# Input loads split into three parts per tile with one semaphore each, and output chunk boundaries redrawn, in a pairwise field-product kernel

A Trainium2 kernel in raw Bass, reviewed for correctness before it was run.

## The reference

~~~python
import numpy as np
import jax
import jax.numpy as jnp
def _softmax(x, axis=-1):
    return jax.nn.softmax(x, axis=axis)
def _gelu(x):
    return jax.nn.gelu(x, approximate=True)
def _silu(x):
    return jax.nn.silu(x)
def _sigmoid(x):
    return jax.nn.sigmoid(x)
def _layernorm(x, axis=-1, eps=1e-05):
    m = jnp.mean(x, axis=axis, keepdims=True)
    v = jnp.var(x, axis=axis, keepdims=True)
    return (x - m) / jnp.sqrt(v + eps)
def _scatter_add(tgt, idx, src, axis=0):
    return tgt.at[idx].add(src)
def _segment_sum(src, seg, n):
    return jax.ops.segment_sum(src, seg, n)
kernel_name = 'mk_rec_standalone_d1_rec_r8_303928'
def setup_inputs(seed: int=0):
    np.random.seed(seed)
    _w = jnp.asarray
    def _rec_inputs():
        import jax
        import jax.numpy as jnp
        _rk = jax.random.key(seed)
        r_inputs = -0.000154849 + 1.00019 * jax.random.normal(jax.random.fold_in(_rk, 1), (512, 40, 64), jnp.float32)
        return r_inputs
    r_inputs = _rec_inputs()
    def _L0_rec_setup():
        import jax, jax.numpy as jnp
        import numpy as np
        FIELD_NUM = 40
        EMBED_DIM = 64
        BATCH = 256
        _I, _J = np.triu_indices(FIELD_NUM, k=1)
        PAIR_I = jnp.asarray(_I)
        PAIR_J = jnp.asarray(_J)
        key = jax.random.key(seed)
        k1, k2 = jax.random.split(key)
        inputs = jax.random.normal(k1, (BATCH, FIELD_NUM, EMBED_DIM), dtype=jnp.float32)
        w = jax.random.normal(k2, (EMBED_DIM, EMBED_DIM), dtype=jnp.float32) * (1.0 / EMBED_DIM) ** 0.5
        return {'inputs': inputs, 'w': w}
    _L0_rec_all = _L0_rec_setup()
    _L0_rec_in = {k: v for k, v in _L0_rec_all.items() if k in ('w',)}
    del _L0_rec_all
    return {'r_inputs': r_inputs, 'L0_rec_w': _L0_rec_in['w']}
def reference(r_inputs, L0_rec_w):
    import jax
    import jax.numpy as jnp
    def _L0_rec_ref(inputs, w):
        import jax, jax.numpy as jnp
        import numpy as np
        FIELD_NUM = 40
        EMBED_DIM = 64
        BATCH = 256
        _I, _J = np.triu_indices(FIELD_NUM, k=1)
        PAIR_I = jnp.asarray(_I)
        PAIR_J = jnp.asarray(_J)
        xw = jnp.einsum('bfd,de->bfe', inputs, w)
        p = xw[:, PAIR_I, :] * inputs[:, PAIR_J, :]
        B = inputs.shape[0]
        return p.reshape(B, -1)
    y = _L0_rec_ref(r_inputs, L0_rec_w)
    return y
_drawn_inputs = setup_inputs
def setup_inputs(seed=0):
    import zlib
    import numpy as np
    out = dict(_drawn_inputs(seed))
    spreads = {}
    factors = {}
    for name, (base, spread) in spreads.items():
        noise = np.random.default_rng([zlib.crc32(name.encode()), seed]).standard_normal(out[name].shape)
        drawn = base * np.exp(spread * noise) if base else spread * noise
        out[name] = jnp.asarray(drawn.astype(out[name].dtype))
    for name, factor in factors.items():
        out[name] = (out[name] * factor).astype(out[name].dtype)
    return out
~~~

## The kernel before

This version passed the check below.

~~~python
from contextlib import ExitStack
import concourse.bass as bass
from concourse import mybir
F32 = mybir.dt.float32
ALU = mybir.AluOpType
P = 128
BANK = 512
PAIR = 2
GROUP = 4
HIGH_GROUPS = 2
DMA_DONE = 16
HALVES = 2
SLOTS = 8
CHUNK_FIRST = [32, 30, 27, 24, 21, 18, 16, 14, 12, 10, 8, 6, 4, 2, 1, 0]
def rec_pair_products(nc: bass.Bass, x: bass.AP, w: bass.AP, out: bass.AP):
    batch, fields, dim = x.shape
    tiles = batch // P
    groups = fields // GROUP
    row = fields * dim
    rounds = tiles // HALVES
    assert batch == rounds * HALVES * P and fields == groups * GROUP and PAIR * dim == P
    def pair_start(i):
        return i * (fields - 1) - i * (i - 1) // 2
    chunk_end = [fields - 1] + CHUNK_FIRST[:-1]
    chunks = list(zip(CHUNK_FIRST, chunk_end))
    chunk_pairs = [pair_start(end) - pair_start(first) for first, end in chunks]
    slot_pairs = max(chunk_pairs)
    uses = len(chunks) // SLOTS
    assert len(chunks) == uses * SLOTS and CHUNK_FIRST[-1] == 0
    x_rows = x.rearrange("b f d -> b (f d)")
    high = (groups - HIGH_GROUPS) * GROUP * dim
    with ExitStack() as ctx:
        def sbuf(name, shape):
            return ctx.enter_context(nc.sbuf_tensor(name, shape, F32))
        def psum(name, shape):
            return ctx.enter_context(nc.psum_tensor(name, shape, F32))
        def sem(name):
            return ctx.enter_context(nc.semaphore(name))
        ident = sbuf("ident", [P, P])
        w_twice = sbuf("w_twice", [P, dim])
        x_sb = sbuf("x_sb", [P, HALVES, row])
        xw_sb = sbuf("xw_sb", [P, HALVES, row])
        xT_sb = sbuf("xT_sb", [P, 2, GROUP // PAIR, P])
        products = sbuf("products", [P, SLOTS, slot_pairs * dim])
        xT_ps = [psum(f"xT_ps{n}", [P, GROUP // PAIR, P]) for n in range(2)]
        xw_ps = [psum(f"xw_ps{n}", [P, PAIR, BANK]) for n in range(2)]
        ident_zeroed = sem("ident_zeroed")
        ident_ready = sem("ident_ready")
        w_landed = [sem("w_landed0"), sem("w_landed1")]
        x_high_landed = [sem(f"x_high_landed{h}") for h in range(HALVES)]
        x_low_landed = [sem(f"x_low_landed{h}") for h in range(HALVES)]
        turned = sem("turned")
        turned_copied = sem("turned_copied")
        projected = sem("projected")
        xw_ready = sem("xw_ready")
        chunk_ready = sem("chunk_ready")
        slot_free = [sem(f"slot_free{s}") for s in range(SLOTS)]
        block = ctx.enter_context(nc.Block())
        def load_x_high(eng, t, half):
            eng.dma_start(x_sb[:, half, high:row],
                          x_rows[bass.ds(t * P, P), high:row]).then_inc(x_high_landed[half], DMA_DONE)
        def load_x_low(eng, t, half):
            eng.dma_start(x_sb[:, half, 0:high],
                          x_rows[bass.ds(t * P, P), 0:high]).then_inc(x_low_landed[half], DMA_DONE)
        @block.sync
        def _(sp):
            def store_tile(t):
                for c, (first, end) in enumerate(chunks):
                    slot = c % SLOTS
                    sp.wait_ge(chunk_ready, t * len(chunks) + (c + 1))
                    sp.nop(nofuse=True)
                    sp.dma_start(out[bass.ds(t * P, P), pair_start(first) * dim:pair_start(end) * dim],
                                 products[:, slot, 0:chunk_pairs[c] * dim]).then_inc(slot_free[slot], DMA_DONE)
            for h, landed in enumerate(w_landed):
                sp.dma_start(w_twice[h * dim:(h + 1) * dim, :], w).then_inc(landed, DMA_DONE)
            load_x_low(sp, 0, 0)
            load_x_high(sp, 1, 1)
            load_x_low(sp, 1, 1)
            with sp.Fori(0, rounds - 1) as r:
                for half in range(HALVES):
                    store_tile(r * HALVES + half)
                    load_x_high(sp, r * HALVES + (half + HALVES), half)
                    load_x_low(sp, r * HALVES + (half + HALVES), half)
            with sp.Fori(tiles - HALVES, tiles) as t:
                store_tile(t)
            for slot in range(SLOTS):
                sp.wait_ge(slot_free[slot], DMA_DONE * (uses * tiles + 1))
        @block.gpsimd
        def _(pool):
            nc.gpsimd.memset(ident[:, :], 0.0).then_inc(ident_zeroed, 1)
            pool.wait_ge(ident_zeroed, 1)
            nc.gpsimd.affine_select(out=ident[:, :], in_=ident[:, :], compare_op=ALU.not_equal, fill=1.0, base=0,
                                    pattern=[[-1, P]], channel_multiplier=1).then_inc(ident_ready, 1)
        @block.tensor
        def _(pe):
            def turn(half, n):
                g = groups - 1 - n
                for k in range(GROUP // PAIR):
                    at = (g * GROUP + k * PAIR) * dim
                    last = nc.tensor.transpose(xT_ps[n % 2][:, k, :], x_sb[:, half, at:at + P], ident[:, :])
                last.then_inc(turned, 1)
            def project(t, n):
                pe.wait_ge(turned_copied, t * groups + (n + 1))
                for f in range(GROUP):
                    pair, side = divmod(f, PAIR)
                    d_rows = slice(side * dim, (side + 1) * dim)
                    last = nc.tensor.matmul(xw_ps[n % 2][:, side, pair * dim:(pair + 1) * dim],
                                            xT_sb[d_rows, n % 2, pair, :], w_twice[d_rows, :], start=True, stop=True)
                last.then_inc(projected, 1)
            pe.wait_ge(ident_ready, 1)
            for landed in w_landed:
                pe.wait_ge(landed, DMA_DONE)
            with pe.Fori(0, rounds) as r:
                for half in range(HALVES):
                    t = r * HALVES + half
                    pe.wait_ge(x_high_landed[half], r * DMA_DONE + DMA_DONE)
                    for n in range(HIGH_GROUPS):
                        turn(half, n)
                    for n in range(HIGH_GROUPS):
                        project(t, n)
                    pe.wait_ge(x_low_landed[half], r * DMA_DONE + DMA_DONE)
                    turn(half, HIGH_GROUPS)
                    for n in range(HIGH_GROUPS, groups):
                        if n + 1 < groups:
                            turn(half, n + 1)
                        project(t, n)
        @block.scalar
        def _(act):
            def copy_turned(t, n):
                act.wait_ge(turned, t * groups + (n + 1))
                nc.scalar.copy(xT_sb[:, n % 2, :, :], xT_ps[n % 2][:, :, :]).then_inc(turned_copied, 1)
            def copy_projected(t, half, n):
                g = groups - 1 - n
                act.wait_ge(projected, t * groups + (n + 1))
                nc.scalar.copy(
                    xw_sb[:, half, g * GROUP * dim:(g + 1) * GROUP * dim].rearrange(
                        "p (pair side e) -> p side pair e", side=PAIR, e=dim),
                    xw_ps[n % 2][:, :, 0:GROUP // PAIR * dim].rearrange(
                        "p side (pair e) -> p side pair e", e=dim)).then_inc(xw_ready, 1)
            load_x_high(act, 0, 0)
            with act.Fori(0, rounds) as r:
                for half in range(HALVES):
                    t = r * HALVES + half
                    for n in range(HIGH_GROUPS):
                        copy_turned(t, n)
                    for n in range(HIGH_GROUPS):
                        copy_projected(t, half, n)
                    copy_turned(t, HIGH_GROUPS)
                    for n in range(HIGH_GROUPS, groups):
                        if n + 1 < groups:
                            copy_turned(t, n + 1)
                        copy_projected(t, half, n)
        @block.vector
        def _(dve):
            for slot in range(SLOTS):
                dve.sem_inc(slot_free[slot], DMA_DONE)
            with dve.Fori(0, rounds) as r:
                for half in range(HALVES):
                    t = r * HALVES + half
                    for c, (first, end) in enumerate(chunks):
                        slot = c % SLOTS
                        dve.wait_ge(slot_free[slot], t * (DMA_DONE * uses) + DMA_DONE * (c // SLOTS + 1))
                        for i in reversed(range(first, end)):
                            if i == fields - 2 or i % GROUP == GROUP - 1:
                                dve.wait_ge(xw_ready, t * groups + (groups - i // GROUP))
                            later = fields - 1 - i
                            at = (pair_start(i) - pair_start(first)) * dim
                            last = nc.vector.tensor_tensor(
                                products[:, slot, at:at + later * dim].rearrange("p (j e) -> p j e", e=dim),
                                xw_sb[:, half, i * dim:(i + 1) * dim].unsqueeze(1).to_broadcast([P, later, dim]),
                                x_sb[:, half, (i + 1) * dim:row].rearrange("p (j e) -> p j e", e=dim), ALU.mult)
                        last.then_inc(chunk_ready, 1)
def kernel(r_inputs, L0_rec_w):
    import numpy as np
    import concourse.bacc as bacc
    from concourse.bass_utils import run_bass_kernel_spmd
    batch, fields, dim = r_inputs.shape
    arrays = {
        "x_dram": np.ascontiguousarray(r_inputs),
        "w_dram": np.ascontiguousarray(L0_rec_w),
    }
    nc = bacc.Bacc("TRN2", target_bir_lowering=False, num_devices=1)
    ins = [nc.dram_tensor(name, a.shape, F32, kind="ExternalInput").ap() for name, a in arrays.items()]
    out_shape = (batch, fields * (fields - 1) // 2 * dim)
    out = nc.dram_tensor("out_dram", out_shape, F32, kind="ExternalOutput").ap()
    rec_pair_products(nc, *ins, out)
    return run_bass_kernel_spmd(nc, [arrays], core_ids=[0]).results[0]["out_dram"]
~~~

## The change

The change aims to start computing sooner on each batch tile. The old two-part load of `x` becomes three parts, the highest four fields, the next four and the remaining 32, so the first transpose waits for only 1 KiB per partition. Each part has its own semaphore per half, and `turn` waits on a part when it reaches that part's first group. The early chunk boundaries in `CHUNK_FIRST` are redrawn while the number of chunks and the slot size stay the same.

~~~diff
--- before.py
+++ after.py
@@ -6,13 +6,13 @@
 P = 128
 BANK = 512
 PAIR = 2
 GROUP = 4
-HIGH_GROUPS = 2
+PART_GROUPS = [1, 1, 8]
 DMA_DONE = 16
 HALVES = 2
 SLOTS = 8
-CHUNK_FIRST = [32, 30, 27, 24, 21, 18, 16, 14, 12, 10, 8, 6, 4, 2, 1, 0]
+CHUNK_FIRST = [32, 29, 26, 23, 20, 18, 16, 14, 12, 10, 8, 6, 4, 2, 1, 0]
 def rec_pair_products(nc: bass.Bass, x: bass.AP, w: bass.AP, out: bass.AP):
     batch, fields, dim = x.shape
     tiles = batch // P
     groups = fields // GROUP
@@ -27,9 +27,10 @@
     slot_pairs = max(chunk_pairs)
     uses = len(chunks) // SLOTS
     assert len(chunks) == uses * SLOTS and CHUNK_FIRST[-1] == 0
     x_rows = x.rearrange("b f d -> b (f d)")
-    high = (groups - HIGH_GROUPS) * GROUP * dim
+    part_first = [sum(PART_GROUPS[:part]) for part in range(len(PART_GROUPS))]
+    assert sum(PART_GROUPS) == groups
     with ExitStack() as ctx:
         def sbuf(name, shape):
             return ctx.enter_context(nc.sbuf_tensor(name, shape, F32))
         def psum(name, shape):
@@ -46,23 +47,21 @@
         xw_ps = [psum(f"xw_ps{n}", [P, PAIR, BANK]) for n in range(2)]
         ident_zeroed = sem("ident_zeroed")
         ident_ready = sem("ident_ready")
         w_landed = [sem("w_landed0"), sem("w_landed1")]
-        x_high_landed = [sem(f"x_high_landed{h}") for h in range(HALVES)]
-        x_low_landed = [sem(f"x_low_landed{h}") for h in range(HALVES)]
+        x_landed = [[sem(f"x_landed{half}_{part}") for part in range(len(PART_GROUPS))] for half in range(HALVES)]
         turned = sem("turned")
         turned_copied = sem("turned_copied")
         projected = sem("projected")
         xw_ready = sem("xw_ready")
         chunk_ready = sem("chunk_ready")
         slot_free = [sem(f"slot_free{s}") for s in range(SLOTS)]
         block = ctx.enter_context(nc.Block())
-        def load_x_high(eng, t, half):
-            eng.dma_start(x_sb[:, half, high:row],
-                          x_rows[bass.ds(t * P, P), high:row]).then_inc(x_high_landed[half], DMA_DONE)
-        def load_x_low(eng, t, half):
-            eng.dma_start(x_sb[:, half, 0:high],
-                          x_rows[bass.ds(t * P, P), 0:high]).then_inc(x_low_landed[half], DMA_DONE)
+        def load_x(eng, t, half, part):
+            end = row - part_first[part] * GROUP * dim
+            begin = end - PART_GROUPS[part] * GROUP * dim
+            eng.dma_start(x_sb[:, half, begin:end],
+                          x_rows[bass.ds(t * P, P), begin:end]).then_inc(x_landed[half][part], DMA_DONE)
         @block.sync
         def _(sp):
             def store_tile(t):
                 for c, (first, end) in enumerate(chunks):
@@ -72,16 +71,17 @@
                     sp.dma_start(out[bass.ds(t * P, P), pair_start(first) * dim:pair_start(end) * dim],
                                  products[:, slot, 0:chunk_pairs[c] * dim]).then_inc(slot_free[slot], DMA_DONE)
             for h, landed in enumerate(w_landed):
                 sp.dma_start(w_twice[h * dim:(h + 1) * dim, :], w).then_inc(landed, DMA_DONE)
-            load_x_low(sp, 0, 0)
-            load_x_high(sp, 1, 1)
-            load_x_low(sp, 1, 1)
+            for part in range(1, len(PART_GROUPS)):
+                load_x(sp, 0, 0, part)
+            for part in range(len(PART_GROUPS)):
+                load_x(sp, 1, 1, part)
             with sp.Fori(0, rounds - 1) as r:
                 for half in range(HALVES):
                     store_tile(r * HALVES + half)
-                    load_x_high(sp, r * HALVES + (half + HALVES), half)
-                    load_x_low(sp, r * HALVES + (half + HALVES), half)
+                    for part in range(len(PART_GROUPS)):
+                        load_x(sp, r * HALVES + (half + HALVES), half, part)
             with sp.Fori(tiles - HALVES, tiles) as t:
                 store_tile(t)
             for slot in range(SLOTS):
                 sp.wait_ge(slot_free[slot], DMA_DONE * (uses * tiles + 1))
@@ -92,9 +92,11 @@
             nc.gpsimd.affine_select(out=ident[:, :], in_=ident[:, :], compare_op=ALU.not_equal, fill=1.0, base=0,
                                     pattern=[[-1, P]], channel_multiplier=1).then_inc(ident_ready, 1)
         @block.tensor
         def _(pe):
-            def turn(half, n):
+            def turn(r, half, n):
+                if n in part_first:
+                    pe.wait_ge(x_landed[half][part_first.index(n)], r * DMA_DONE + DMA_DONE)
                 g = groups - 1 - n
                 for k in range(GROUP // PAIR):
                     at = (g * GROUP + k * PAIR) * dim
                     last = nc.tensor.transpose(xT_ps[n % 2][:, k, :], x_sb[:, half, at:at + P], ident[:, :])
@@ -112,18 +114,16 @@
                 pe.wait_ge(landed, DMA_DONE)
             with pe.Fori(0, rounds) as r:
                 for half in range(HALVES):
                     t = r * HALVES + half
-                    pe.wait_ge(x_high_landed[half], r * DMA_DONE + DMA_DONE)
-                    for n in range(HIGH_GROUPS):
-                        turn(half, n)
-                    for n in range(HIGH_GROUPS):
-                        project(t, n)
-                    pe.wait_ge(x_low_landed[half], r * DMA_DONE + DMA_DONE)
-                    turn(half, HIGH_GROUPS)
-                    for n in range(HIGH_GROUPS, groups):
+                    turn(r, half, 0)
+                    turn(r, half, 1)
+                    project(t, 0)
+                    project(t, 1)
+                    turn(r, half, 2)
+                    for n in range(2, groups):
                         if n + 1 < groups:
-                            turn(half, n + 1)
+                            turn(r, half, n + 1)
                         project(t, n)
         @block.scalar
         def _(act):
             def copy_turned(t, n):
@@ -136,18 +136,18 @@
                     xw_sb[:, half, g * GROUP * dim:(g + 1) * GROUP * dim].rearrange(
                         "p (pair side e) -> p side pair e", side=PAIR, e=dim),
                     xw_ps[n % 2][:, :, 0:GROUP // PAIR * dim].rearrange(
                         "p side (pair e) -> p side pair e", e=dim)).then_inc(xw_ready, 1)
-            load_x_high(act, 0, 0)
+            load_x(act, 0, 0, 0)
             with act.Fori(0, rounds) as r:
                 for half in range(HALVES):
                     t = r * HALVES + half
-                    for n in range(HIGH_GROUPS):
-                        copy_turned(t, n)
-                    for n in range(HIGH_GROUPS):
-                        copy_projected(t, half, n)
-                    copy_turned(t, HIGH_GROUPS)
-                    for n in range(HIGH_GROUPS, groups):
+                    copy_turned(t, 0)
+                    copy_turned(t, 1)
+                    copy_projected(t, half, 0)
+                    copy_projected(t, half, 1)
+                    copy_turned(t, 2)
+                    for n in range(2, groups):
                         if n + 1 < groups:
                             copy_turned(t, n + 1)
                         copy_projected(t, half, n)
         @block.vector
~~~

## The check

The check is the build for the chip, then a run in the instruction-level simulator with its race detector on. The run must end, and the outputs must be finite and agree with the reference within bounds. The ways it can end:

A. it passes
B. a data race: two accesses to the same memory (SBUF, PSUM or DRAM) that nothing orders, a PSUM bank conflict among them
C. a semaphore race: a wait that different increments can meet, or an increment or clear that is not ordered with a wait and can change what the wait sees
D. deadlock or hang: instructions wait on each other for ever, whether the build finds the cycle, the simulator stops, or the run times out
E. NaN or inf turns up in an output or on the way
F. wrong values: finite, but they differ from the reference by more than the check allows
G. a read of memory that was never written or still holds another tile's data, or an access out of bounds
H. the build refuses the kernel: no space, an operand or instruction that the hardware rules do not allow, or a check of the builder such as low-precision accumulation
I. the chip stops the program with an error

## The review, before the run

Sizes: `tiles` = 4, `rounds` = 2, `groups` = 10, `row` = 2560.

**Part bounds against the groups read.** `part_first` is [0, 1, 2]. `load_x` gives part 0 columns 2304–2560, part 1 2048–2304 and part 2 0–2048. `turn` with n=0 reads g=9 (2304–2560), n=1 reads g=8 (2048–2304), and n=2..9 read 0–2048. The wait under `if n in part_first` therefore falls before the first read of every part. The three parts cover the row with no gap or overlap.

**`x_landed` counts.** Each of the six semaphores gets one DMA per round. Tile 0 part 0 comes from `load_x(act, 0, 0, 0)`, tile 0 parts 1 and 2 and all of tile 1 from the SP prologue, and tiles 2 and 3 from the single trip of `Fori(0, rounds - 1)`. The totals are 16 then 32, against waits of `r * DMA_DONE + DMA_DONE` = 16 and 32. The second load is issued only after `store_tile(t)` has waited for the tile's last chunk, which follows PE's wait on the first load. Two loads never fill one semaphore together.

**Overwriting `x_sb`.** Before reloading a half, SP has seen `chunk_ready` = 16(t+1). DVE's last `xw_ready` wait in a tile is at i=3, for t·10+10. That follows ACT's last copy and PE's `project(t, 9)`, and so every transpose of the tile. DVE and PE have both finished reading the half.

**DVE's reads of `x_sb`.** DVE never waits on `x_landed`. It is ordered through PE's wait, `turned`, `turned_copied`, `projected` and `xw_ready`. Row i reads only fields above i, which lie in groups whose `xw_ready` count has already been met.

**Overwriting `xw_sb`.** ACT writes tile t+2 only after its load has landed, and that load was issued after DVE finished tile t. This is safe.

**PSUM and `xT_sb`.** PE's order is still turn 0, turn 1, project 0, project 1, turn 2, then turn n+1 before project n.
- `xT_ps`: turn 2 follows project 0's wait on `turned_copied`, and turn 4 follows project 2's. The next tile's turn 0 follows project 9.
- `xw_ps`: project n waits for `copy_turned` n. In ACT's in-order queue that comes after `copy_projected` n−2.
- `xT_sb`: `copy_turned` n waits for turn n, which PE issues after project n−2.

The only new PE event is a wait before turn 1. The bank layout is unchanged, and the two `side` row tiles still write different banks of `xw_ps`. Turn n+1 could already overlap the copy of turn n in the old version, so the new wait adds no new kind of overlap.

**Chunks.** The pair counts are 28, 27, 36, 45, 54, 41, 45, 49, 53, 57, 61, 65, 69, 73, 38, 39, which sum to 780. The maximum stays 73, so `products` still takes 8·73·64·4 = 149,504 bytes per partition. All SBUF tensors come to about 193,000 bytes, under the roughly 208 KiB usable. There are 16 chunks, so `uses` = 2. The row index i still falls from 38 to 0 across chunks, so each group's wait (i = 38, 35, 31, 27, …, 3) precedes the first use of that group under any boundaries. `at` and the output slice both derive from `pair_start`.

**`slot_free`.** It receives 16 from DVE, then 16 per store. The wait is 32t + 16(c//8 + 1) and the final value is 16·9 = 144. This is unchanged.

**Deadlock.** PE's added wait depends only on a load that SP has already queued. In round 0 that load is in the prologue, before any store wait. In round 1 it follows `store_tile(t)`, which needs only tile t. ACT's order still matches PE's. There is no cycle.

**Build, reads and numerics.** Two more semaphores are used. The wait expressions in `r` are ones already present. `ident`, both halves of `w_twice` and every `x_sb` column are written before use. The arithmetic is unchanged fp32.

The least trusted place is the wait inside `turn`, since it now carries all the ordering for three separate loads. The bounds and counts above close it.

A 95%, B 1.5%, C 1%, D 0.8%, E 0.2%, F 0.5%, G 0.4%, H 0.5%, I 0.1%.

Forecast: A

## The result

The version passed the check.

## Why

The riskiest place is the match between what a part loads and what `turn` reads after waiting for it. Groups run from the top of the row, since `g = groups - 1 - n`, and `load_x` counts from the top as well, with `end = row - part_first[part] * GROUP * dim`. Part 0 is columns 2304–2560, part 1 is 2048–2304 and part 2 is 0–2048. Those are exactly the columns that n=0, n=1 and n=2..9 read.

The wait sits under `if n in part_first`, before the transposes, and PE issues n in rising order. Every read of `x_sb` by PE therefore follows its part's load. Had `load_x` counted from column 0, turn 0 would have waited for columns 0–256 and read 2304–2560, with nothing to order that read after the load of those columns (not run).

The second place is the count. Each of the six `x_landed` semaphores gets one DMA per round, so it reaches 16 and then 32, and PE waits for `r * DMA_DONE + DMA_DONE`. The term in `r` is why `turn` gained that argument. With a plain 16, the round 1 wait would pass on the round 0 load (not run).

With one semaphore per half for all three parts, a wait for 16 could be met by increments from different loads in flight together. The Trainium skill's page "DMA: Bandwidth & Descriptors" describes that hazard and asks for one semaphore per slot in flight. The list indexed by half and part follows that rule.

The third place is the reload of a half. SP issues the three loads after `store_tile(t)`, whose last wait is for `chunk_ready` at 16(t+1). DVE reaches that count only after its wait at i=3 for `xw_ready` at 10t+10. That wait follows `project(t, 9)`, which comes after the tile's last transpose in PE order. All three new loads lie behind that one chain, so splitting the load opened no earlier write.

DVE reads `x_sb` without waiting on any load. It is covered because row i needs only fields above i, in groups whose `xw_ready` has already been counted. That depends on PE transposing from the top down, and the change kept this order.

The double buffers keep their old order: turn 0, turn 1, project 0, project 1, turn 2, then turn n+1 before project n. ACT's copies are in the same order. Issuing turn 2 before project 0 would have let PE overwrite `xT_ps[0]` before any wait on ACT's copy of it (not run).

The redrawn chunks change sizes only. They hold 780 pairs in 16 chunks, the largest still 73, so `uses` stays 2 and `products` keeps its size. Offsets in the slot and in the output both come from `pair_start`.

The passing run agrees with this account. It does not show which ordering would fail first if removed, and no timing is shown, so whether compute starts sooner is unsettled.

## On a chip

The pass leaves speed open, and it leaves open real DMA completion times with three loads of a half in flight; separate semaphores and waits for the full 16 are what the skill page on DMA asks for. Bank placement also matters on a chip: TensorE may write one of the two `xT_ps` tensors, 1 KiB per partition each, while ScalarE reads the other. The check counts a PSUM bank conflict as a race and reported none, but where the allocator puts the two is not shown. This rests on the code and the skill pages; no chip run is shown.

## The review in hindsight

The forecast was right. The deciding step was working the part bounds into column numbers and setting them beside the columns each `turn` reads, then counting each `x_landed` semaphore to 16 and 32 against its waits. The second key step was tracing DVE's unguarded reads of `x_sb` through `xw_ready` and not assuming a direct wait.

The reload was closed by a full chain from `store_tile(t)` back to the last transpose, which covers all three new loads at once.

One point was closed by inheritance. "The bank layout is unchanged" leans on the earlier passing version and does not work out whether `xT_ps0` and `xT_ps1` share a bank. That is sound for judging this change, because their declarations and the overlap of turn n+1 with the copy of turn n are the same as before. It would not be enough for a kernel with no passing predecessor.

## What to carry to other kernels

When one load is split into several, write out the range each part fills and the range each consumer reads after its wait, in the same units and counted from the same end. Give each part that can be in flight its own semaphore, make the wait value grow with the loop trip, and check that a part is not loaded again before its last load has been waited for. Then find the readers that have no wait of their own on the load, and trace the chain that orders them after the data arrives. For every reader, with or without such a wait, trace what makes it finish before the buffer is refilled.
